# A change to a kernel

A Trainium2 kernel in raw Bass for eight cores. Each change is traced through the code before it is run; then its result is given, and at the end why.

## The inputs

From the reference program:

~~~python
kernel_name = 'mk_seq_postln_d1_jaxref_1024_c0ec82'
~~~

The reference program's inputs, by name, type and shape, before any split over the cores:

~~~text
L0_attn_resid: float32 [8, 4096, 1024]
L0_attn_W_Q: float32 [1024, 16, 64]
L0_attn_W_K: float32 [1024, 8, 64]
L0_attn_W_V: float32 [1024, 8, 64]
L0_attn_W_out: float32 [64, 16, 1024]
L0_attn_b_out: float32 [1024]
L0_ffn_wqkv: float32 [2, 1024, 1536]
L0_ffn_q_scale: float32 [2, 64]
L0_ffn_k_scale: float32 [2, 64]
L0_ffn_wo: float32 [2, 512, 1024]
L0_ffn_ln_g: float32 [2, 1024]
L0_ffn_ln_b: float32 [2, 1024]
L0_ffn_w1: float32 [2, 1024, 5460]
L0_ffn_b1: float32 [2, 5460]
L0_ffn_w2: float32 [2, 2730, 1024]
L0_ffn_b2: float32 [2, 1024]
~~~

## The kernel

This version passes the check below. Parts that the changes do not touch are left out, as marked.

~~~python
import numpy as np
import ml_dtypes
from contextlib import ExitStack
import concourse.bass as bass
import concourse.mybir as mybir
from concourse.bass_utils import run_bass_kernel_spmd
F32 = mybir.dt.float32
BF16 = mybir.dt.bfloat16
AF = mybir.ActivationFunctionType
ALU = mybir.AluOpType
T = 4096
D = 1024
NC = 8
QB = 512
NQB = T // QB
EPS = 1e-5
XW = 4160
XO = 64
NJ = 22
JW = [128] * 21 + [42]
HID = 2730
DEBUG = False
class Count:
    def __init__(self, sem):
        self.sem = sem
        self.val = 0
def p1_step_parts(b, s):
    if s < 4 * b:
        return [(s, 0, 512, 0, None)]
    if s == 4 * b:
        return [(4 * b, 0, 512, 0, 0)]
    if s == 4 * b + 1:
        return [(4 * b + 1, 128, 384, 128, 128), (4 * b + 3, 384, 128, 0, 0)]
    return [(4 * b + 2, 256, 256, 256, 256)]
def p1_first_col(b, s):
    return 256 if s == 4 * b + 2 else 0
def p1_plan():
    steps, start = [], []
    for b in range(NQB):
        start.append(len(steps))
        for p in range(8):
            for s in range(4 * b + 3):
                steps.append((b, p, s))
    start.append(len(steps))
    parts = {}
    def put(it, unit, c0=0, c1=NC):
        parts.setdefault(it, []).append((unit, c0, c1))
    def spread(its, group):
        pieces = []
        for u in group:
            n = 1 if u[0] in ("AT", "CT") else NC
            pieces += [(u, c) for c in range(n)]
        for i, (u, c) in enumerate(pieces):
            it = its[(i * len(its)) // len(pieces)]
            if u[0] in ("AT", "CT"):
                put(it, u)
            elif it in parts and parts[it][-1][0] == u and parts[it][-1][2] == c:
                parts[it][-1] = (u, parts[it][-1][1], c + 1)
            else:
                put(it, u, c, c + 1)
    for b in range(NQB):
        nxt, bef = b + 1 < NQB, b >= 1
        n = 4 * b + 3
        K = [("K", b + 1, i) for i in range(4)] if nxt else []
        V = [("V", b + 1, i) for i in range(4)] if nxt else []
# ... lines 66 to 75 stand in the diff
                put(i0, ("Q", b + 1, p - 1))
            spread(range(i0 + 1, i0 + n) if n > 3 else range(i0, i0 + n), groups[p])
    for i in range(8):
        put(start[NQB] + 6 + i // 2, ("W", NQB - 1, i))
    for i in range(4):
        put(start[NQB] + 14 + i, ("CT", NQB - 1, i))
    return steps, start, parts
def p1_outer_attention(nc, dr, ident_bf, mk):
    ctx = ExitStack()
    en = ctx.enter_context
    sems = []
    def sem(n):
        sems.append(nc.alloc_semaphore(name="p1_" + n))
        return sems[-1]
    wq_s = en(nc.sbuf_tensor("a_wq", [128, NC, D], BF16))
    wk_s = en(nc.sbuf_tensor("a_wk", [128, NC, 512], BF16))
    wv_s = en(nc.sbuf_tensor("a_wv", [128, NC, 512], BF16))
    wo_s = en(nc.sbuf_tensor("a_wo", [128, NC, D], BF16))
    bo_s = en(nc.sbuf_tensor("a_bo", [128, D], F32))
    kt = en(nc.sbuf_tensor("a_kt", [128, 4, T], BF16))
    vt = en(nc.sbuf_tensor("a_vt", [128, T // 128, 4, 192], BF16))
    qt = en(nc.sbuf_tensor("a_qt", [128, 8, 512], BF16))
    xT = en(nc.sbuf_tensor("a_xT", [128, NC, 512], BF16))
    xin = en(nc.sbuf_tensor("a_xin", [128, 2, D], BF16))
    pt = en(nc.sbuf_tensor("a_pt", [128, 4, 2, 512], BF16))
    zc = en(nc.sbuf_tensor("a_zc", [128, 2, 512], F32))
    rd = en(nc.sbuf_tensor("a_rd", [128, 512], F32))
    zt = en(nc.sbuf_tensor("a_zt", [128, 2, 8, 512], BF16))
    y = en(nc.sbuf_tensor("a_y", [128, 4, D], F32))
    yb = en(nc.sbuf_tensor("a_yb", [128, 2, D], BF16))
    xs = en(nc.sbuf_tensor("a_xs", [128, NC, 256], BF16))
    st = en(nc.sbuf_tensor("a_st", [128, 4, 12], F32))
    mv = en(nc.sbuf_tensor("a_mv", [128, 4, 4], F32))
# ... lines 109 to 115 stand in the diff
    x1_out = [sem(f"x1_out{i}") for i in range(4)]
    xt_out = sem("xt_out")
    ones_set = sem("ones_set")
    res_set = sem("res_set")
    s_done = sem("s_done")
    e_done = sem("e_done")
    pv_done = sem("pv_done")
    z_copied = sem("z_copied")
    den_ln = sem("den_ln")
    den_inv = sem("den_inv")
    zt_done = sem("zt_done")
    f_done = sem("f_done")
    f_free = sem("f_free")
    y_var = sem("y_var")
    y_ln = sem("y_ln")
    y_rstd = sem("y_rstd")
    y_norm = sem("y_norm")
    yb_set = sem("yb_set")
    v_own = sem("v_own")
    steps, start, parts = p1_plan()
    NG = len(steps)
    last_it = max(max(parts), NG + 4)
    n_st = lambda b: 4 * b + 3
    pair_last = [start[b] + (p + 1) * n_st(b) - 1 for b in range(NQB) for p in range(8)]
    pv_at = {}
# ... lines 141 to 147 stand in the diff
    w_tile_it = {}
    for it in units:
        for kind, b, i in units[it]:
            if kind == "W" and i % 2 == 1:
                w_tile_it[b, i // 2] = it
    def unit_done(kind, b, i):
        return unit_no[kind, b, i] + 1
    with nc.Block() as blk:
        @blk.gpsimd
        def _(g):
            def load_x(tile):
                if tile >= 2:
                    g.wait_ge(f_done, unit_done("AT", (tile - 2) // 4, (tile - 2) % 4))
                g.dma_start(xin[:, tile % 2, :], dr["resid"][tile * 128:(tile + 1) * 128, :]
                            ).then_inc(x_in[tile % 2], 16)
# ... lines 163 to 187 stand in the diff
            sy.dma_start(bo_s[:, :], dr["bout"]).then_inc(bo_in, 16)
            for i in range(4):
                sy.dma_start(y[:, i, :], dr["resid"][i * 128:(i + 1) * 128, :]
                             ).then_inc(xr_in[i], 16)
            def store_x1(b, i):
                t0 = (4 * b + i) * 128
                sy.wait_ge(y_norm, 4 * b + i + 1)
                sy.dma_start(dr["x1"][1 + t0:1 + t0 + 128, :], y[:, i, :]).then_inc(x1_out[i], 16)
            def store_xT(b, h):
                t0 = b * 512 + h * 256
                sy.wait_ge(f_free, unit_done("CT", b, 2 * h + 1))
                sy.dma_start(dr["xT1"][:, XO + t0:XO + t0 + 256]
                             .rearrange("(c p) j -> p c j", p=128), xs[:, :, :]
                             ).then_inc(xt_out, 16)
            for b in range(NQB):
                for i in range(3):
                    store_x1(b, i)
                store_xT(b, 0)
                store_x1(b, 3)
                for i in range(4):
                    if b + 1 < NQB:
                        t0 = (4 * (b + 1) + i) * 128
                        sy.wait_ge(x1_out[i], 16 * (b + 1))
                        sy.wait_ge(yb_set, 4 * b + i + 1)
                        sy.dma_start(y[:, i, :], dr["resid"][t0:t0 + 128, :]
                                     ).then_inc(xr_in[i], 16)
                store_xT(b, 1)
            for i in range(4):
                sy.wait_ge(x1_out[i], 16 * NQB)
            sy.wait_ge(xt_out, 32 * NQB)
        @blk.tensor
        def _(t):
            def wait_bank(n):
                if n >= 2:
                    t.wait_ge(f_free, n - 1)
            def unit(kind, b, i, c0=0, c1=NC):
                n = unit_no[kind, b, i]
                out = ps_f[n % 2]
                if c0 == 0:
                    wait_bank(n)
                if kind == "AT":
                    tile = 4 * b + i
                    t.wait_ge(x_in[tile % 2], 16 * (tile // 2 + 1))
                    for c in range(NC):
                        inst = t.transpose(out[:, :].bitcast(BF16)[:, c * 128:(c + 1) * 128],
                                           xin[:, tile % 2, c * 128:(c + 1) * 128],
                                           ident_bf[:, :])
                elif kind == "CT":
                    t.wait_ge(yb_set, 4 * b + i + 1)
                    for c in range(NC):
                        inst = t.transpose(out[:, :].bitcast(BF16)[:, c * 128:(c + 1) * 128],
                                           yb[:, i % 2, c * 128:(c + 1) * 128], ident_bf[:, :])
                elif kind == "K":
                    if c0 == 0:
                        t.wait_ge(w_in[0], 16)
                        t.wait_ge(f_free, unit_done("AT", b, 3))
                    for c in range(c0, c1):
                        inst = t.matmul(out[:, :], wk_s[:, c, i * 128:(i + 1) * 128], xT[:, c, :],
                                        start=(c == 0), stop=(c == NC - 1))
# ... lines 247 to 259 stand in the diff
                                        start=(c == 0), stop=(c == NC - 1))
                else:
                    if c0 == 0:
                        t.wait_ge(w_in[3], 64)
                        t.wait_ge(zt_done, 16 * (b + 1))
                    tile, h = i // 2, i % 2
                    for c in range(c0, c1):
                        inst = t.matmul(out[:, :], zt[:, b % 2, c, tile * 128:(tile + 1) * 128],
                                        wo_s[:, c, h * 512:(h + 1) * 512],
                                        start=(c == 0), stop=(c == NC - 1))
                if c1 == NC:
                    inst.then_inc(f_done, 1)
            def scores(g):
                b, p, s = steps[g]
                if g >= 2:
                    t.wait_ge(e_done, g - 1)
                if s == 0:
                    t.wait_ge(f_free, unit_done("Q", b, p))
                    if p == 0:
                        t.wait_ge(f_free, unit_done("K", b, 3))
                parts = p1_step_parts(b, s)
                masked = [q for q in parts if q[4] is not None]
                for n, (k, q0, w, c0, _m) in enumerate(parts):
                    for h in range(2):
                        inst = t.matmul(ps_s[g % 2][:, h, c0:c0 + w],
                                        kt[h * 64:h * 64 + 64, p // 2, k * 128:(k + 1) * 128],
                                        qt[h * 64:h * 64 + 64, p, q0:q0 + w],
                                        start=(n == 0), stop=not masked, skip_group_check=True)
                for n, (_k, _q, _w, _c, m) in enumerate(masked):
                    for h in range(2):
                        inst = t.matmul(ps_s[g % 2][:, h, m:m + 128], ident_bf[:, :], mk[:, :],
                                        start=False, stop=(n == len(masked) - 1),
                                        skip_group_check=True)
                inst.then_inc(s_done, 1)
            def values(g):
                b, p, s = steps[g]
                pi = 8 * b + p
                t.wait_ge(e_done, g + 1)
                if s == 0:
                    t.wait_ge(ones_set, 1)
                    t.wait_ge(f_free, unit_done("V", b, 3))
                    if pi >= 1:
                        t.wait_ge(z_copied, 2 * pi)
                parts = p1_step_parts(b, s)
                for n, (k, q0, w, c0, _m) in enumerate(parts):
                    for h in range(2):
                        inst = t.matmul(ps_z[h][:, q0:q0 + w],
                                        vt[:, k, p // 2, h * 64:h * 64 + 128],
                                        pt[:, g % 4, h, c0:c0 + w],
                                        start=(s == 0 and n == 0),
                                        stop=(s == n_st(b) - 1), skip_group_check=True)
                inst.then_inc(pv_done, 1)
            for u in first_units:
                unit(*u)
            for it in range(last_it + 1):
                if it < NG:
                    scores(it)
                for u, c0, c1 in parts.get(it, []):
                    unit(*u, c0, c1)
                for g in pv_at.get(it, []):
                    values(g)
        @blk.scalar
        def _(s):
            def den(pi):
                s.wait_ge(z_copied, 2 * (pi + 1))
                if pi >= 1:
                    s.wait_ge(zt_done, 2 * pi)
                s.activation(rd[0:64, :], zc[64:128, 0, :], AF.Ln).then_inc(den_ln, 1)
                s.activation(rd[64:128, :], zc[0:64, 1, :], AF.Ln).then_inc(den_ln, 1)
                s.wait_ge(den_ln, 2 * (pi + 1))
                s.activation(rd[:, :], rd[:, :], AF.Exp, scale=-1.0).then_inc(den_inv, 1)
            def rstd(b, i):
                n = 4 * b + i
                s.wait_ge(y_var, n + 1)
                s.activation(mv[:, i, 2:3], mv[:, i, 2:3], AF.Ln).then_inc(y_ln, 1)
                s.wait_ge(y_ln, n + 1)
                s.activation(mv[:, i, 3:4], mv[:, i, 2:3], AF.Exp, scale=-0.5
                             ).then_inc(y_rstd, 1)
            for it in range(last_it + 4):
                if it < NG:
# ... lines 340 to 346 left out
                for pi in range(8 * NQB):
# ... lines 348 to 353 left out
        def _(v):
            own = Count(v_own)
            def unit_out(kind, b, i):
# ... lines 357 to 359 left out
                if kind == "AT":
                    if i == 0 and b >= 1:
                        v.wait_ge(f_done, unit_done("Q", b - 1, 7))
                    v.tensor_copy(xT[:, :, i * 128:(i + 1) * 128],
                                  src[:, :].bitcast(BF16).rearrange("p (c j) -> p c j", c=NC)
                                  ).then_inc(f_free, 1)
                elif kind == "CT":
# ... lines 367 to 369 left out
                    v.tensor_copy(xs[:, :, (i % 2) * 128:(i % 2) * 128 + 128],
                                  src[:, :].bitcast(BF16).rearrange("p (c j) -> p c j", c=NC)
                                  ).then_inc(f_free, 1)
                elif kind == "K":
                    v.tensor_copy(kt[:, i, b * 512:(b + 1) * 512], src[:, :]).then_inc(f_free, 1)
                elif kind == "V":
                    v.tensor_copy(
                        bass.AP(vt, (4 * b + i) * 768,
                                [[(T // 128) * 768, 128], [192, 4], [128, 2], [1, 64]]),
                        src[:, :].rearrange("p (a e d) -> p a e d", a=4, e=2)
                    ).then_inc(f_free, 1)
                elif kind == "Q":
                    if b >= 1:
                        v.wait_ge(s_done, pair_last[8 * (b - 1) + i] + 1)
                    v.tensor_copy(qt[:, i, :], src[:, :]).then_inc(f_free, 1)
                else:
                    tile, h = i // 2, i % 2
                    v.wait_ge(res_set, 4 * b + tile + 1)
                    v.tensor_tensor(y[:, tile, h * 512:(h + 1) * 512], src[:, :],
                                    y[:, tile, h * 512:(h + 1) * 512], ALU.add
                                    ).then_inc(f_free, 1)
                    v.wait_ge(f_free, n + 1)
# ... lines 392 to 407 left out
            def z_scale(pi):
                b, p = pi // 8, pi % 8
                v.wait_ge(den_inv, pi + 1)
                if b >= 2:
                    v.wait_ge(f_done, unit_done("W", b - 2, 7))
# ... lines 413 to 416 left out
            def normalize(b, i):
# ... lines 418 to 422 left out
                if n >= 2:
                    v.wait_ge(f_done, unit_done("CT", (n - 2) // 4, (n - 2) % 4))
# ... lines 425 to 427 left out
            for it in range(last_it + 6):
                for pi in range(8 * NQB):
# ... lines 430 to 433 left out
                for pi in range(8 * NQB):
# ... lines 435 to 456 left out
def p2_plan():
    steps, start = [], []
    for tb in range(NQB):
# ... lines 460 to 465 left out
    def new_block(tb):
        return ([("QK", tb, m) for m in range(8)] + [("V", tb, i) for i in range(4)]
                + [("SS", tb, 0)] + [("IB", tb, m) for m in (0, 4, 1, 5, 2, 6, 3, 7)])
    for tb in range(NQB):
        qk = [("QK", tb + 1, m) for m in range(8)] if tb + 1 < NQB else []
        rest = new_block(tb + 1)[8:] if tb + 1 < NQB else []
        wo = [("W", tb - 1, i) for i in range(8)] if tb else []
# ... lines 473 to 479 left out
        weight = {"QK": 8, "V": 8, "SS": 8, "IB": 1, "W": 4}
# ... lines 481 to 486 left out
    for i in range(8):
        units.setdefault(start[NQB] + 5 + i // 2, []).append(("W", NQB - 1, i))
    return steps, start, units, new_block(0)
def p2_inner_attention(nc, dr, layer, x_in_d, xT_d, x_out_d, ident_bf, mk_i):
# ... lines 491 to 494 left out
    def sem(n):
        sems.append(nc.alloc_semaphore(name=f"p2{L}_{n}"))
        return sems[-1]
    sb = lambda n, shape, dt: en(nc.sbuf_tensor(f"b{L}_{n}", shape, dt))
# ... lines 499 to 513 left out
    vt = sb("vt", [128, 12, 4, 192], BF16)
# ... lines 515 to 531 left out
    ones_set = sem("ones_set")
# ... lines 533 to 554 left out
    pair_last = [start[tb] + (p + 1) * n_st(tb) - 1 for tb in range(NQB) for p in range(4)]
# ... lines 556 to 564 left out
    def unit_done(kind, tb, i):
        return unit_no[kind, tb, i] + 1
    with nc.Block() as blk:
        @blk.gpsimd
        def _(g):
# ... lines 570 to 593 left out
            g.memset(vt[:, :, :, 64:128], 1.0).then_inc(ones_set, 1)
            g.wait_ge(con_in, 48)
            for tb in range(NQB):
# ... lines 597 to 600 left out
        def _(sy):
            def load_x(tb):
                if tb >= 2:
                    sy.wait_ge(f_done, max(unit_done("V", tb - 2, 3), unit_done("QK", tb - 2, 7)))
                c0 = XO + tb * 512
                sy.dma_start(xs[:, tb % 2, 0:4, :],
                             xT_d[0:512, c0:c0 + 512].rearrange("(c p) j -> p c j", p=128)
                             ).then_inc(x_in[tb % 2], 16)
                sy.dma_start(xs[:, tb % 2, 4:8, :],
                             xT_d[512:1024, c0 - 1:c0 + 511]
                             .rearrange("(c p) j -> p c j", p=128)).then_inc(x_in[tb % 2], 16)
# ... lines 612 to 621 left out
            load_x(0)
# ... lines 623 to 626 left out
            load_x(1)
# ... lines 628 to 630 left out
            for tb in range(NQB):
                if tb >= 1:
                    for i in range(4):
                        t0 = 1 + (4 * (tb - 1) + i) * 128
                        sy.wait_ge(f_out, out_of("W", tb - 1, 2 * i + 1))
                        sy.dma_start(x_out_d[t0:t0 + 128, :], xr[:, i, :]).then_inc(x_out[i], 16)
                if tb + 2 < NQB:
                    load_x(tb + 2)
# ... lines 639 to 642 left out
            for i in range(4):
                t0 = 1 + (4 * (NQB - 1) + i) * 128
                sy.wait_ge(f_out, out_of("W", NQB - 1, 2 * i + 1))
                sy.dma_start(x_out_d[t0:t0 + 128, :], xr[:, i, :]).then_inc(x_out[i], 16)
            for i in range(4):
                sy.wait_ge(x_out[i], 16 * NQB)
        @blk.tensor
        def _(t):
            def unit(kind, tb, i):
# ... lines 652 to 659 left out
                if kind in ("QK", "V"):
# ... lines 661 to 666 left out
                elif kind == "V":
# ... lines 668 to 713 left out
            def values(g):
# ... lines 715 to 717 left out
                if s == 0:
                    t.wait_ge(ones_set, 1)
                    t.wait_ge(f_out, out_of("V", tb, 3))
                    if pi >= 1:
                        t.wait_ge(z_copied, 2 * pi)
                for n, (k, q0, w, _m, _a) in enumerate(p2_step_parts(tb, s)):
                    c0 = p2_column(tb, s, n, q0)
                    for h in range(2):
                        inst = t.matmul(ps_z[h][:, q0:q0 + w],
                                        vt[:, key_tile(tb, k), p, h * 64:h * 64 + 128],
# ... lines 728 to 740 left out
        def _(s):
            def take_qk(tb, m):
# ... lines 743 to 752 left out
                if tb >= 1:
                    s.wait_ge(f_done, unit_done("SS", tb - 1, 0))
                s.activation(sq[:, m, :], qf[:, n % 4, :], AF.Square).then_inc(sq_set, 1)
            def norm(tb):
# ... lines 757 to 760 left out
                if tb >= 1:
                    s.wait_ge(f_done, unit_done("IB", tb - 1, 7))
# ... lines 763 to 776 left out
            for it in range(last_it + 4):
# ... lines 778 to 791 left out
                for pi in range(4 * NQB):
# ... lines 793 to 795 left out
        def _(v):
            def unit_out(kind, tb, i):
# ... lines 798 to 813 left out
                if kind == "V":
                    if tb >= 2:
                        v.wait_ge(pv_done, start[tb - 1])
                    v.tensor_copy(
                        bass.AP(vt, ((4 * tb + i) % 12) * 768,
# ... lines 819 to 844 left out
            def z_scale(pi):
                tb, p = pi // 4, pi % 4
                v.wait_ge(den_inv, pi + 1)
                if tb >= 2:
                    v.wait_ge(f_done, unit_done("W", tb - 2, 7))
# ... lines 850 to 856 left out
            for it in range(last_it + 4):
                for pi in range(4 * NQB):
# ... lines 859 to 862 left out
                for pi in range(4 * NQB):
# ... lines 864 to 884 left out
def p3_inner_ffn(nc, dr, layer, x_in_d, x_out_d, xT_out_d, x1_d, out_d, ident_bf):
# ... lines 886 to 890 left out
    def sem(n):
        sems.append(nc.alloc_semaphore(name=f"p3{L}_{n}"))
        return sems[-1]
    sb = lambda n, shape, dt: en(nc.sbuf_tensor(f"c{L}_{n}", shape, dt))
# ... lines 895 to 959 left out
    def unit_done(*u):
        return unit_no[u] + 1
    with nc.Block() as blk:
        @blk.gpsimd
        def _(g):
            def load_w1(n):
                q, j, a = n // (2 * NJ), (n % (2 * NJ)) // 2, n % 2
                if n >= NW:
                    old = n - NW
                    g.wait_ge(m_done, unit_done("ga"[old % 2], old // (2 * NJ),
# ... lines 970 to 1127 left out
        def _(s):
# ... lines 1129 to 1134 left out
            def turned(kind, q, i):
# ... lines 1136 to 1138 left out
                if kind == "h":
                    s.wait_ge(con_in, 48)
                    if q >= 1:
                        s.wait_ge(m_done, unit_done("a", q - 1, NJ - 1, 1))
# ... lines 1143 to 1188 left out
        def _(v):
# ... lines 1190 to 1211 left out
            def gate(q, j, h):
# ... lines 1213 to 1215 left out
                if q >= 1 and j == 0:
                    v.wait_ge(m_done, unit_done("y", q - 1, NT - 1, 1))
# ... lines 1218 to 1279 left out
def build_program():
# ... lines 1281 to 1293 left out
    dr = {}
    dr["resid"] = given("resid", [T, D])
    dr["wq"] = given("wq", [128, NC, D])
# ... lines 1297 to 1362 left out
def kernel(**inputs):
# ... lines 1364 to 1392 left out
    shared = dict(
# ... lines 1394 to 1400 left out
        wq=chunks(f32("L0_attn_W_Q").reshape(D, D)[:, hperm]),
# ... lines 1402 to 1434 left out
~~~

## The check

Each version is built for the chip and then run in the instruction-level simulator with its race detector on. The run must end, and the outputs must be finite and agree with the reference within bounds. A version can fail by a data race, a semaphore race, a deadlock, NaN or inf, wrong values, a read of memory that it has not written, or a refusal by the build. The simulator fills memory that was never written with NaN and refuses most reads of bytes that still belong to an earlier tile.

## Change 1, to the kernel above

~~~diff
--- before.py
+++ after.py
@@ -66,10 +66,13 @@
         AT = [("AT", b + 1, i) for i in range(4)] if nxt else []
         W = [("W", b - 1, i) for i in range(8)] if bef else []
         CT = [("CT", b - 1, i) for i in range(4)] if bef else []
-        groups = [AT + K[0:2], W[0:2], W[2:4] + CT[0:1], W[4:6] + CT[1:2], W[6:8] + CT[2:3],
-                  K[2:4] + CT[3:4], V[0:2], V[2:4]]
+        groups = [AT[0:2] + V[0:2] + AT[2:4], W[0:2], W[2:4] + CT[0:1], W[4:6] + CT[1:2],
+                  W[6:8] + CT[2:3], K[0:2] + CT[3:4], K[2:4], V[2:4]]
         for p in range(8):
             i0 = start[b] + p * n + 2
+            if b == 0 and p == 0:
+                for i in range(2, 8):
+                    put(i // 2 - 1, ("Q", 0, i))
             if p == 0 and bef:
                 put(i0, ("Q", b, 7))
             elif p >= 1 and nxt:
@@ -109,7 +112,7 @@
     ps_s = [en(nc.psum_tensor(f"a_pss{i}", [128, 2, 512], F32)) for i in range(2)]
     ps_z = [en(nc.psum_tensor(f"a_psz{i}", [128, 512], F32)) for i in range(2)]
     ps_f = [en(nc.psum_tensor(f"a_psf{i}", [128, 512], F32)) for i in range(2)]
-    w_in = [sem(f"w_in{i}") for i in range(4)]
+    w_in = [sem(f"w_in{i}") for i in range(5)]
     bo_in = sem("bo_in")
     x_in = [sem(f"x_in{i}") for i in range(2)]
     xr_in = [sem(f"xr_in{i}") for i in range(4)]
@@ -141,7 +144,7 @@
     for g, (b, p, s) in enumerate(steps):
         pv_at.setdefault(g + (3 if s == 0 else 2), []).append(g)
     first_units = ([("AT", 0, i) for i in range(4)] + [("K", 0, i) for i in range(4)]
-                   + [("V", 0, i) for i in range(4)] + [("Q", 0, i) for i in range(8)])
+                   + [("Q", 0, i) for i in range(2)] + [("V", 0, i) for i in range(4)])
     units = {it: [u for u, _c0, c1 in parts[it] if c1 == NC] for it in sorted(parts)}
     order = first_units + [u for it in sorted(units) for u in units[it]]
     unit_no = {u: i for i, u in enumerate(order)}
@@ -163,25 +166,26 @@
             def add_bias(b, i):
                 g.wait_ge(xr_in[i], 16 * (b + 1))
                 g.tensor_tensor(y[:, i, :], y[:, i, :], bo_s[:, :], ALU.add).then_inc(res_set, 1)
-            load_x(0)
-            load_x(1)
+            g.memset(vt[:, :, :, 64:128], 1.0).then_inc(ones_set, 1)
+            for tile in range(4):
+                load_x(tile)
             g.dma_start(wk_s[:, :, :], dr["wk"]).then_inc(w_in[0], 16)
-            g.memset(vt[:, :, :, 64:128], 1.0).then_inc(ones_set, 1)
-            load_x(2)
-            load_x(3)
+            g.dma_start(wq_s[:, :, 0:256], dr["wq"][:, :, 0:256]).then_inc(w_in[2], 16)
             g.dma_start(wv_s[:, :, :], dr["wv"]).then_inc(w_in[1], 16)
-            for c in range(0, NC, 2):
-                g.dma_start(wq_s[:, c:c + 2, :], dr["wq"][:, c:c + 2, :]).then_inc(w_in[2], 16)
+            g.dma_start(wq_s[:, :, 256:512], dr["wq"][:, :, 256:512]).then_inc(w_in[4], 16)
+            g.dma_start(wq_s[:, :, 512:D], dr["wq"][:, :, 512:D]).then_inc(w_in[4], 16)
             load_x(4)
             load_x(5)
             for c in range(0, NC, 2):
                 g.dma_start(wo_s[:, c:c + 2, :], dr["wo"][:, c:c + 2, :]).then_inc(w_in[3], 16)
             g.wait_ge(bo_in, 16)
             for b in range(NQB + 1):
+                for tile in range(4 * b + 6, min(4 * b + 8, 4 * NQB)):
+                    load_x(tile)
                 if b >= 1:
                     for i in range(4):
                         add_bias(b - 1, i)
-                for tile in range(4 * b + 6, min(4 * b + 10, 4 * NQB)):
+                for tile in range(4 * b + 8, min(4 * b + 10, 4 * NQB)):
                     load_x(tile)
         @blk.sync
         def _(sy):
@@ -247,13 +251,15 @@
                 elif kind == "V":
                     if c0 == 0:
                         t.wait_ge(w_in[1], 16)
-                        t.wait_ge(f_free, unit_done("AT", b, 3))
+                        t.wait_ge(f_free, unit_done("AT", b, i))
                     for c in range(c0, c1):
                         inst = t.matmul(out[:, :], xT[:, c, i * 128:(i + 1) * 128], wv_s[:, c, :],
                                         start=(c == 0), stop=(c == NC - 1))
                 elif kind == "Q":
                     if c0 == 0:
-                        t.wait_ge(w_in[2], 64)
+                        t.wait_ge(w_in[2], 16)
+                        if i >= 2:
+                            t.wait_ge(w_in[4], 32)
                         t.wait_ge(f_free, unit_done("AT", b, 3))
                     for c in range(c0, c1):
                         inst = t.matmul(out[:, :], wq_s[:, c, i * 128:(i + 1) * 128], xT[:, c, :],
~~~

### Trace

1. Hunks in order.
   - Groups: pair 0 now spreads `AT[0:2] + V[0:2] + AT[2:4]`. `K[0:2]` moves to pair 5 and `K[2:4]` to pair 6; `V[2:4]` stays at pair 7.
   - Q(0,2..7) move to iterations 0 to 2 through `put(i // 2 - 1, ...)`.
   - `w_in` grows from 4 to 5 semaphores.
   - `first_units` becomes AT, K, Q(0,0..1), V.
   - GpSimd: the memset goes first, x tiles 0..3 follow, and `wq_s` is loaded in three column pieces. In the loop, tiles 4b+6 and 4b+7 load before `add_bias(b-1)`.
   - PE: V waits for AT(b,i) only. Q waits `w_in[2]` at 16, plus `w_in[4]` at 32 for i >= 2.

2. Unit numbering. `unit_no` follows `first_units`, then the completions per iteration in list order, so a unit must not open while another is half done.
   - For b=0, p=0, n=3: i0=2 and the spread uses range(2,5). Iterations 0, 1 and 2 receive Q2/Q3, Q4/Q5 and Q6/Q7. These puts run before `spread`, so iteration 2 lists Q6, Q7, then AT(1,0).
   - The spread has 1+1+8+8+1+1=20 pieces at index i*3//20. Iteration 2 gets AT0, AT1 and V0 chunks 0..4. Iteration 3 gets V0 chunks 5..7 and V1 chunks 0..3. Iteration 4 gets V1 chunks 4..7, AT2 and AT3.
   - Q(1,0) is at i0=5, after all of them. For n=7 the spread covers i0+1..i0+6 and the next pair's Q sits at i0+7. No two units overlap while open, so the order PE executes equals `order`.

3. Can xT be overwritten too early? The vector engine's AT copy has `if i == 0 and b >= 1: v.wait_ge(f_done, unit_done("Q", b - 1, 7))`.
   - For b=1, Q(0,7) is numbered just before AT(1,0), and K(0), V(0), Q(0,0..6) are all lower. The skill's TensorE page states that MATMULs complete in program order, so this count covers every reader.
   - For later blocks, Q(b,7) is at start[b]+2, while V(b,2..3) end by start[b]+1 and K(b) end in pair 6. Every reader precedes Q(b,7).

4. Does V read xT columns not yet written? V(b,i) reads `xT[:, c, i * 128:(i + 1) * 128]` and now waits `unit_done("AT", b, i)`. AT i writes exactly those columns. AT2 and AT3 write columns 256..511, which are disjoint from 0..255. K and Q, which read all 512 columns, keep the wait on AT(b,3).

5. Weights. Q(0,0) and Q(0,1) read columns 0..255, brought by one DMA onto `w_in[2]` (16). Q(i>=2) read 256..1023, brought by two DMAs onto `w_in[4]`; 32 is the full total, so no partial count can satisfy it. The three slices 0:256, 256:512 and 512:D tile the 1024 columns. Both sides keep partitions outermost, with runs of 512 or 1024 bytes on the `wq_s` side, about 1024 runs per DMA. No printed reader uses the old 64 count.

6. Ones in vt. The memset writes columns 64..127 of each 192. V copies write 0..63 and 128..191 (steps `[192, 4], [128, 2], [1, 64]`). `values` still waits `ones_set` and V(b,3), so the earlier memset changes no order that matters.

7. Does the GpSimd queue stall?
   - Startup: load 2 waits for AT(0,0) and load 3 for AT(0,1). Those need tiles 0 and 1, already issued, and no weights. wk, wq and wv follow.
   - Loop b=0: tiles 6 and 7 wait for AT(1,0) and AT(1,1), whose tiles 4 and 5 were loaded earlier; 8 and 9 wait for AT(1,2) and AT(1,3).
   - Loop b=1: tile 10 waits for AT(2,0) and tile 11 for AT(2,1), before `add_bias(0)`. Could these need that bias? `res_set` is awaited only in W, and W(0) starts at pair 1 of block 1, after the pair 0 that holds AT(2,*). No cycle.
   - b=6 loads 30 and 31; b=7 gives range(34,32), empty; b=8 only adds the bias of block 7. All 32 tiles load once.

8. First score steps. scores(0) needs Q(0,0) and K(0,3), both in `first_units`. scores(3) needs Q(0,1); scores(6) needs Q(0,2), issued at iteration 0. values(0) at iteration 3 needs V(0,3), also in `first_units`.

9. PSUM banks. Every unit still opens with `wait_bank(n)`, that is `f_free >= n-1`, so PE writes bank n%2 only after unit n-2 was copied out. Q units moved among score steps write `ps_f`, separate from `ps_s` and `ps_z`.

10. Could the denser iteration cause a cycle with the z copies? At iteration 4 PE runs scores(4), V1's end, AT2, AT3, then values(2), which finishes pair 0. AT3 needs V1 copied by the vector engine. If the z copy of pair 0, which needs values(2), stood before V1's copy in vector order, the two queues would block each other. Block 1 has the same shape: pieces 17, 18 and 19 all land in the last iteration, where pair 0's last values run.
    - The deciding placement is in left-out lines. The printed schedule leaves slack: values of the next pair's s=0 run at g+3, that is pair_last+4, so the copy can sit one iteration after pair_last+2, behind iteration 4's units. Nothing printed shows a cycle.

11. Later consumers. scores of block b+1 need K(b+1,3), now finished in pair 6. values need V(b+1,3), finished by start[b+1]+1, before that block's first values at start[b+1]+3. kt and vt have distinct slots per block, so earlier V writes meet no old reader. CT keeps its pairs, so yb, xs and the stores see the same order.

12. Weighing. The printed waits cover every moved read and write. The riskiest new access is V(b+1,0..1) reading xT while AT2 and AT3 are still to come; it is closed by `t.wait_ge(f_free, unit_done("AT", b, i))` and the disjoint columns. The remaining doubt is the unprinted position of the z copy against V1's copy, a possible deadlock. The forecast is a pass.

Verdict before the run: it passes the check (chance of passing: 83 in 100).

### Result

The version passed the check. It also gave the right result on a Trainium2 chip.

## Why change 1 passed

A near version deadlocked:

~~~text
DeadlockException: Deadlock detected!
simulate(): machine quiescent with 5 timeline(s) still parked — deadlock:
  Core 0: DVE waits for PE, PE waits for DVE.
  Core 0: DVE is stuck at I-14581 (EventSemaphore, just before kernel.py:368): p1_f_done (Sem129) is 17 and must be >= 30. PE I-635 (Matmult, kernel.py:255) would add 1, but comes 16 instructions after I-619, where PE is stuck; 238 more instructions would add to it.
  Core 0: PE is stuck at I-619 (EventSemaphore, just before kernel.py:255): p1_f_free (Sem130) is 15 and must be >= 16. DVE I-14582 (TensorCopy, kernel.py:368) would add 1, but comes 1 instruction after I-14581, where DVE is stuck; 240 more instructions would add to it.
[cut]
~~~

From that version to this one:

~~~diff
--- before.py
+++ after.py
@@ -71,6 +71,7 @@
         for p in range(8):
             i0 = start[b] + p * n + 2
-            if b == 0 and p < 6:
-                put(i0 - 1, ("Q", 0, p + 2))
+            if b == 0 and p == 0:
+                for i in range(2, 8):
+                    put(i // 2 - 1, ("Q", 0, i))
             if p == 0 and bef:
                 put(i0, ("Q", b, 7))
~~~

The place where it could most easily have broken is pair 0 of block 0. There V(1,0) and V(1,1) now stand right behind AT(1,0) and AT(1,1). The vector copy of AT(1,0) overwrites xT, so it first runs `v.wait_ge(f_done, unit_done("Q", b - 1, 7))`. V(1,0) on PE waits for that copy, through `unit_done("AT", b, i)` and `wait_bank`. So PE must issue Q(0,7) before V(1,0). The line that ensures it is `put(i // 2 - 1, ("Q", 0, i))`: Q(0,6) and Q(0,7) enter iteration 2 before `spread` appends AT(1,0). Fourteen units precede, so Q(0,7) completes as number 20 and AT(1,0) is number 21.

The near version used `put(i0 - 1, ("Q", 0, p + 2))`, which put Q(0,2) to Q(0,7) at iterations 1, 4, 7, 10, 13 and 16. AT(1,0) and AT(1,1) became units 16 and 17 and V(1,0) unit 18, with Q(0,7) at 30. The message shows this: DVE I-14581 needs `p1_f_done` at 30 and has 17, while PE I-619 needs `p1_f_free` at 16 and has 15.

The deciding rule comes from the code: PE issues units in plan order, so a vector copy that PE waits for must not itself wait for a unit that PE issues after that point. The rest of the path held in the simulator and on the chip.

The trace in hindsight. Step 3 decided it: "Q(0,7) is numbered just before AT(1,0)", with step 2's list for iteration 2 giving the order. Recounted: 20 pieces split 7, 7 and 6 over iterations 2 to 4, and all 32 x tiles load once. Step 10 rested on left-out lines for where the z copy of pair 0 stands against V1's copy; the pass settles that no deadlock arises there. Step 3 used the wait to rule out an early overwrite, and did not say outright that a later Q(0,7) would make DVE and PE wait on each other.

To carry over. When units that wait on a vector copy are moved forward in a PE plan, check that every unit which that copy itself waits for is issued on PE before them, the first block's special placements included.
